# A change to a kernel

A Trainium2 kernel in raw Bass. Each change is traced through the code before it is run; then its result is given, and at the end why.

## The inputs

From the reference program:

~~~python
kernel_name = 'mk_hybrid_d1_jaxref_r8_67dea5'
~~~

The reference program's inputs, by name, type and shape:

~~~text
L0_attn_a_x: float32 [8, 512, 128]
L0_attn_a_Wi: float32 [128, 512]
L0_attn_a_bi: float32 [512]
L0_attn_a_Wx: float32 [256, 384]
L0_attn_a_bx: float32 [384]
L0_attn_a_Wdt: float32 [64, 256]
L0_attn_a_bdt: float32 [256]
L0_attn_a_A_log: float32 [256, 64]
L0_attn_a_Dp: float32 [256]
L0_attn_a_Wo: float32 [256, 128]
L0_attn_a_bo: float32 [128]
L0_attn_a_gamma: float32 [128]
L0_attn_a_beta: float32 [128]
L0_attn_b_Lambda_re: float32 [64]
L0_attn_b_Lambda_im: float32 [64]
L0_attn_b_B: float32 [64, 128, 2]
L0_attn_b_C: float32 [128, 64, 2]
L0_attn_b_D: float32 [128]
L0_attn_b_log_step: float32 [64, 1]
L0_ffn_Wg: float32 [128, 8]
L0_ffn_W1: float32 [8, 128, 256]
L0_ffn_W2: float32 [8, 128, 256]
L0_ffn_W3: float32 [8, 256, 128]
~~~

## The kernel

This version passes the check below. Parts that the changes do not touch are left out, as marked.

~~~python
from contextlib import ExitStack
import concourse.bass as bass
from concourse import mybir
ALU = mybir.AluOpType
ACT = mybir.ActivationFunctionType
F32 = mybir.dt.float32
BF16 = mybir.dt.bfloat16
I32 = mybir.dt.int32
AX_X = mybir.AxisListType.X
NB, L, D = 8, 512, 128
DI, NS = 256, 64
E, HID = 8, 256
TT = L // 128
PAIRS = DI // 2
HALF = PAIRS // 2
QUADS, PER_QUAD = 4, 16
EPS = 1e-5
LOWEST = -1e30
DUOS, DUO_HALF = PAIRS // 2, PAIRS // 4
# ... lines 20 to 30 stand in the diff
    return tile_at(m, 2 * e + 1) + 1 + Y_LAG
S5_AT = MOE_AT[1] + output_at(1, E - 1) + ADD_LAG + 1
# ... lines 33 to 45 stand in the diff
    (0, "H", "xnT"), (2, "G", "in0"), (3, "H", "in1"), (5, "G", "in2"), (6, "H", "in3"), (10, "G", "draw"),
    (11, "H", "Bp"), (12, "G", "C0"), (13, "H", "C1"), (16, "G", "dt0"), (17, "H", "dt1"))]
for _m, _s in MOE_AT.items():
    PE_STEPS += [(_s + tile_at(_m, _j), "post", "H", f"h{_m}_{_j}") for _j in range(2 * E)]
    PE_STEPS += [(_s + tile_at(_m, _j) + 1, "post", "G", f"g{_m}_{_j}") for _j in range(2 * E)]
    PE_STEPS += [(_s + output_at(_m, _e), "post", "Y", f"y{_m}_{_e}") for _e in range(E)]
PE_STEPS.sort(key=lambda s: (s[0], s[1] != "post"))
SLOT = {name: slot for slot, _, _, name in PE_STEPS}
BANK = {name: bank for _, _, bank, name in PE_STEPS}
# ... lines 55 to 59 left out
    return sorted([(MOE_AT[m], "lg", 0)] + [(MOE_AT[m] + tile_at(m, j), "h", j) for j in range(2 * E)]
                  + [(MOE_AT[m] + tile_at(m, j) + 1, "g", j) for j in range(2 * E)]
                  + [(MOE_AT[m] + output_at(m, e), "y", e) for e in range(E)], key=lambda s: s[0])
# ... lines 63 to 66 left out
class Turn:
    def __init__(self, b, pre, post, pres, posts):
        self.b, self.pre, self.post, self.pres, self.posts = b, pre, post, pres, posts
    def before(self, name):
        bank = BANK[name]
        steps = [s for s in PE_STEPS if s[2] == bank]
        per = {kind: sum(s[1] == kind for s in steps) for kind in ("pre", "post")}
        here = [s[3] for s in steps if (s[1] == "pre" and self.pre) or (s[1] == "post" and self.post)]
        return 1 + self.pres * per["pre"] + self.posts * per["post"] + here.index(name)
# ... lines 76 to 82 left out
def known(n, below):
    return isinstance(n, int) and n < below
def weave(pair, tasks):
    todo = [[t, next(t, None)] for t in tasks]
    for slot in range(PAIRS if pair else 0):
        pair(slot)
        for t in todo:
            while t[1] is not None and t[1] <= slot:
                t[1] = next(t[0], None)
    while any(t[1] is not None for t in todo):
        t = min((t for t in todo if t[1] is not None), key=lambda t: t[1])
        t[1] = next(t[0], None)
def hybrid_kernel(nc, x, Wi, bi, Wx, bx, Wdt, bdt, A_log, Dp, Wo, bo, gamma, beta, Lre, Lim, SB, SC, SD, log_step,
                  Wg, W1, W2, W3, c_ident, c_sel, c_wsum, c_rev, u_rows, out):
    d_rows = nc.dram_tensor("d_rows", (NB, DI, L), F32, kind="Internal").ap()
    b_rows = nc.dram_tensor("b_rows", (NB, NS, L), F32, kind="Internal").ap()
    with ExitStack() as ctx:
        def sb(name, shape, dt=F32):
            return ctx.enter_context(nc.sbuf_tensor(name, shape, dt))
        def sem(name):
            return ctx.enter_context(nc.semaphore(name))
# ... lines 104 to 109 left out
        hbi = sb("hbi", [128, 4]); bxd = sb("bxd", [NS, 1]); bxb = sb("bxb", [NS, 1]); bxc = sb("bxc", [128, 2])
        bdts = sb("bdts", [128, 2]); dps_ = sb("dps_", [128, 2]); bcs = sb("bcs", [128, 3, D])
# ... lines 112 to 115 left out
        cosT = sb("cosT", [128, L]); sinT = sb("sinT", [128, L]); rT = sb("rT", [128, L]); sdt = sb("sdt", [128, 1])
        xnew = sb("xnew", [128, TT, D]); xn = sb("xn", [128, TT, D]); xnT = sb("xnT", [128, L])
        th = sb("th", [128, 2, L]); vh = sb("vh", [128, 2, L]); spa, du, dl = th, th, vh
        xs = sb("xs", [128, 2, L]); sres = sb("sres", [128, 2, L])
        draw = sb("draw", [NS, L]); btmp = sb("btmp", [NS, L]); cm = sb("cm", [128, 2, L])
        dr = sb("dr", [128, 2, QUADS, L]); ur = sb("ur", [128, 2, QUADS, L]); br = sb("br", [128, PER_QUAD, L])
        cg = sb("cg", [128, 2, L]); xd = sb("xd", [128, 2, L]); resa = sb("resa", [128, TT, D])
# ... lines 123 to 130 stand in the diff
        bb, cc = nrm[0:NS, :, :], x1[:, 0:2, :].rearrange("p j (c n) -> p j c n", c=2)
        zt = [tq[:, 0, :], tq[:, 1, :], sq[:, 0, :], sq[:, 1, :]]
        yT = zt[2]
        banks = {n: ctx.enter_context(nc.psum_tensor("bank" + n, [128, 512], F32)) for n in "HGY"}
        da = [ctx.enter_context(nc.psum_tensor(f"da{j}", [128, 2, 512], F32)) for j in range(D_RING)]
        ys = ctx.enter_context(nc.psum_tensor("ys", [128, 512], F32))
        filled = {n: sem("filled" + n) for n in "HGY"}
# ... lines 138 to 159 stand in the diff
            weave(None, [pre_a(Turn(-1, True, False, 0, 0))])
            scan(Turn(0, True, False, 1, 0))
# ... lines 162 to 165 left out
        def tasks_of(t, pre_a, post, extra=()):
            return ([post(t)] if t.post else []) + ([pre_a(t)] if t.pre else []) + list(extra)
        @block.sync
        def _(sp):
            loaded = []
            def load(dst, src):
                loaded.append(sp.dma_start(dst, src).then_inc(loads if len(loaded) < EARLY_LOADS else late_loads, 16))
# ... lines 173 to 178 left out
            sp.dma_start(xnew[:, :, :], x[0].rearrange("(a p) c -> p a c", p=128)).then_inc(x_in, 16)
# ... lines 180 to 201 left out
            load(w3[:, :, :, :], W3.rearrange("e (k p) c -> p e k c", p=128))
            assert len(loaded) == EARLY_LOADS + LATE_LOADS
            def store_b(t):
                i = t.b + 1
# ... lines 206 to 214 stand in the diff
                sp.wait_ge(steps_stored[half], 32 * i + 32)
                sp.nop(nofuse=True)
                if not known(i, 1):
                    sp.wait_ge(decay_ready, PAIRS * (i - 1) + HALF * (half + 1))
                    sp.nop(nofuse=True)
                    sp.wait_ge(product_ready, DUOS * (i - 1) + DUO_HALF * (half + 1))
                    sp.nop(nofuse=True)
                for rows_, dst, landed in ((d_rows, dr, delta_in), (u_rows, ur, input_in)):
                    src = rows_[i, 128 * half:128 * half + 128, :].rearrange("(i q) t -> i (q t)", q=QUADS)
                    sp.dma_start(dst[:, half, :, :].rearrange("p q t -> p (q t)"), src.unsqueeze(1).to_broadcast([32, QUADS, QUADS * L])).then_inc(landed[half], 16)
            def load_b(i, chunk):
                sp.wait_ge(b_stored, 16 * i + 16)
                sp.nop(nofuse=True)
                if not known(i, 1):
                    sp.wait_ge(product_ready, DUOS * (i - 1) + DUO_HALF + 2 * PER_CHUNK * (chunk + 1))
                    sp.nop(nofuse=True)
                src = b_rows[i].rearrange("(j n) t -> j (n t)", j=QUADS)[:, PER_CHUNK * chunk * L:PER_CHUNK * (chunk + 1) * L]
                sp.dma_start(br[:, PER_CHUNK * chunk:PER_CHUNK * (chunk + 1), :].rearrange("p n t -> p (n t)"),
                             src.unsqueeze(0).to_broadcast([32, QUADS, PER_CHUNK * L])).then_inc(b_in[chunk], 16)
            def pre_a(t):
                i = t.b + 1
                first = known(t.b, 0)
                if not first:
                    yield PRE_AT - 14
                    sp.wait_ge(normed[0], 4 * i)
                    sp.nop(nofuse=True)
                    sp.dma_start(xnew[:, :, :], x[i].rearrange("(a p) c -> p a c", p=128)).then_inc(x_in, 16)
                yield SLOT["Bp"] + 4
                store_b(t)
                yield HALF + 18
# ... lines 245 to 255 stand in the diff
                    for chunk in (1, 2):
                        yield HALF + 18 + 16 * chunk
                        load_b(i, chunk)
            def post(t):
                c = t.b - 1
                yield 0
                if not known(c, 1):
                    sp.wait_ge(x_out, 16 * c)
                    sp.nop(nofuse=True)
                sp.dma_start(x1[:, :, :], x[c].rearrange("(a p) c -> p a c", p=128)).then_inc(residual_in, 16)
                yield PAIRS - 1
                sp.wait_ge(sequence_done, c + 1)
                sp.nop(nofuse=True)
                sp.dma_start(out[c].rearrange("(a p) c -> p a c", p=128), x1[:, :, :]).then_inc(x_out, 16)
            def scan(t):
                def pair(k):
# ... lines 272 to 283 left out
        def _(pe):
# ... lines 285 to 289 left out
            def turn_tiles(t, name, src):
                p = claim(t, name)
                for a in range(TT):
                    ins = nc.tensor.transpose(p[:, a * 128:(a + 1) * 128], src(a), ident[:, :])
# ... lines 294 to 298 left out
            nc.tensor.matmul(banks["H"][:, 0:3 * D], ones1, rows[:, :, :].rearrange("a n c -> a (n c)"),
                             start=True, stop=True).then_inc(rows_spread, 1)
            pe.wait_ge(setup_done, 1)
            def diagonal_setup():
                yield MATRICES_AT
                pe.wait_ge(late_loads, 16 * LATE_LOADS)
                pe.wait_ge(matrices_ready, 1)
                for j in range(4):
                    nc.tensor.transpose(banks["Y"][:, j * 64:(j + 1) * 64], bb[:, j, :], ident[0:64, 0:64])
                for j in range(2):
                    ins = nc.tensor.transpose(banks["Y"][:, 256 + j * 128:256 + (j + 1) * 128], cc[:, j, :, :].rearrange("h c p -> h (c p)"), ident[:, :])
                ins.then_inc(matrices_turned, 1)
            def pre_a(t):
                i = t.b + 1
                yield SLOT["xnT"]
                pe.wait_ge(normed[0], 4 * i + 4)
                turn_tiles(t, "xnT", lambda a: xn[:, a, :])
                for m in range(4):
                    yield SLOT[f"in{m}"]
                    p = claim(t, f"in{m}")
                    if m == 0:
                        pe.wait_ge(drained[BANK["xnT"]], t.before("xnT") + 1)
                    is_filled(t, f"in{m}", nc.tensor.matmul(p[:, :], wi[:, m * 128:(m + 1) * 128], xnT[:, :],
                                                            start=True, stop=True))
                for name, lhs in (("draw", lambda k: wx[:, k, 0:NS]), ("Bp", lambda k: wx[:, k, NS:2 * NS]),
                                  ("C0", lambda k: wx[:, k, 2 * NS:2 * NS + 128]),
                                  ("C1", lambda k: wx[:, k, 2 * NS + 128:2 * NS + 256])):
# ... lines 326 to 332 stand in the diff
                    is_filled(t, name, ins)
                for m in range(2):
                    yield SLOT[f"dt{m}"]
                    p = claim(t, f"dt{m}")
                    if m == 0:
                        pe.wait_ge(drained[BANK["draw"]], t.before("draw") + 1)
                    is_filled(t, f"dt{m}", nc.tensor.matmul(p[:, :], wdt[:, m * 128:(m + 1) * 128], draw[:, :],
                                                            start=True, stop=True))
            def moe(t, m):
# ... lines 342 to 344 left out
                pe.wait_ge(normed[lnk], 4 * c + 4)
                turn_tiles(t, f"x{2 * m - 1}T", lambda a: nrm[:, a, :])
                for slot, name, n in moe_pe(m):
                    yield slot
                    if name == "lg":
                        p = claim(t, f"lg{m}")
                        for a in range(TT):
                            ins = nc.tensor.matmul(p[:, a * E:(a + 1) * E], nT[:, a * 128:(a + 1) * 128], wg[:, :],
# ... lines 353 to 356 left out
                        is_filled(t, f"{name}{m}_{n}", nc.tensor.matmul(p[:, :], wt[:, n // 2, n % 2 * 128:n % 2 * 128 + 128],
                                                                        nT[:, :], start=True, stop=True))
# ... lines 359 to 364 stand in the diff
                                                       w3[:, n, k, :], start=(k == 0), stop=(k == 1))
                        is_filled(t, f"y{m}_{n}", ins)
            def post(t):
# ... lines 368 to 374 stand in the diff
                                               start=(k == 0), stop=(k == 1))
                is_filled(t, "z", ins)
                yield from moe(t, 1)
                yield SLOT["uT"]
                pe.wait_ge(normed[3], 4 * c + 4)
                turn_tiles(t, "uT", lambda a: nrm[:, a, :])
                yield SLOT["P1"]
                for k, name in enumerate(("P1", "P2")):
                    p = claim(t, name)
                    if k == 0:
                        pe.wait_ge(drained[BANK["uT"]], t.before("uT") + 1)
                    is_filled(t, name, nc.tensor.matmul(p[:, :], mb[:, k, :], nT[:, :], start=True, stop=True))
                yield SLOT["s5"]
# ... lines 388 to 394 stand in the diff
                turn_tiles(t, "s5t", lambda a: yT[:, a * 128:(a + 1) * 128])
                yield from moe(t, 2)
            def scan(t):
                def sum_states(group):
                    n, half = group % PER_QUAD, group // PER_QUAD
                    pe.wait_ge(scanned, DUOS * t.b + 2 * group + 2)
                    if n == 0 and not known(32 * t.b + group, 1):
                        pe.wait_ge(ys_taken, 2 * t.b + half)
                    for q in range(QUADS):
                        ins = nc.tensor.matmul(ys[32 * q:32 * q + 32, :], wsum[:, :], h[:, (2 * group + q // 2) % H_RING, q % 2, :],
                                               start=(n == 0), stop=(n == PER_QUAD - 1))
                    ins.then_inc(summed, 1)
                def pair(k):
# ... lines 408 to 416 left out
        def _(act):
            A = nc.scalar.activation
            def got(t, name):
                act.wait_ge(filled[BANK[name]], t.before(name) + 1)
                return banks[BANK[name]]
            def copy_out(t, name, dst, src=None, func=ACT.Copy, **kw):
                p = got(t, name)
                A(dst, p[:, :] if src is None else src(p), func, **kw).then_inc(drained[BANK[name]], 1)
            act.wait_ge(loads, 16 * EARLY_LOADS)
            A(al[:, :, :], al[:, :, :], ACT.Exp).then_inc(setup_a, 1)
            act.wait_ge(setup_done, 1)
            def diagonal_setup():
                yield 1
                act.wait_ge(late_loads, 16 * LATE_LOADS)
                A(s5w[:, 0:1], s5p[:, 2:3], ACT.Exp).then_inc(diagonal_a, 1)
                yield 8
                act.wait_ge(angles_ready, 1)
# ... lines 434 to 453 stand in the diff
                if not known(i, 1):
                    act.wait_ge(b_stored, 16 * i)
                    act.wait_ge(gate_ready, 2 * i)
                copy_out(t, "Bp", btmp[:, :], lambda p: p[0:NS, :], ACT.Identity, bias=bxb[:, 0:1])
                for m in range(2):
                    yield SLOT[f"C{m}"] + 1
                    copy_out(t, f"C{m}", cm[:, m, :], None, ACT.Identity, bias=bxc[:, m:m + 1])
# ... lines 461 to 469 stand in the diff
                yield SLOT["dt1"] + 4
                act.wait_ge(exp_ready, i + 1)
                A(spa[:, :, :], spa[:, :, :], ACT.Ln, bias=one_col[:, 0:1]).then_inc(log_ready, 1)
            def moe(t, m):
# ... lines 474 to 476 left out
                for j in range(2 * E):
                    yield SLOT[f"h{m}_{j}"] + 1
                    p = got(t, f"h{m}_{j}")
# ... lines 480 to 493 stand in the diff
                    duo = k // 2
                    if k % HALF == 0:
                        act.wait_ge(delta_in[half], 16 * t.b + 16)
                    if k % 2 == 0 and not known(DUOS * t.b + duo, D_RING):
# ... lines 498 to 537 stand in the diff
                        return
                    half, n, q = tile_of(k)
                    duo = k // 2
                    if k % HALF == 0:
                        pool.wait_ge(input_in[half], 16 * t.b + 16)
                    if half == 0 and k % (QUADS * PER_CHUNK) == 0:
                        pool.wait_ge(b_in[n // PER_CHUNK], 16 * t.b + 16)
# ... lines 545 to 551 stand in the diff
        @block.vector
        def _(v):
            V = nc.vector
            step = [0]
            def got(t, name):
                v.wait_ge(filled[BANK[name]], t.before(name) + 1)
                return banks[BANK[name]]
            def drain(name, ins):
                ins.then_inc(drained[BANK[name]], 1)
            def chain(ins):
                step[0] += 1
                ins.then_inc(setup_chain, 1)
                v.wait_ge(setup_chain, step[0])
# ... lines 565 to 576 left out
            chain(V.tensor_copy(bcs[:, :, :].rearrange("p n c -> p (n c)"), banks["H"][:, 0:3 * D]))
# ... lines 578 to 580 left out
            def diagonal_setup():
# ... lines 582 to 654 left out
                chain(V.tensor_scalar(rT[:, :], cosT[:, :], 0.0, er, ALU.mult, ALU.add))
                yield MATRICES_AT + 2
                v.wait_ge(matrices_turned, 1)
# ... lines 658 to 664 stand in the diff
                v.wait_ge(stats_ready[k], 4 * i + 4)
                v.nop(nofuse=True)
                for a in range(TT):
# ... lines 668 to 703 stand in the diff
            def take_sums(b, half, t, at):
                yield at
# ... lines 706 to 766 stand in the diff
                for slot, name, n in moe_v(m):
                    yield slot
                    if name == "h":
                        p = got(t, f"h{m}_{n}")
                        v.wait_ge(hidden_tanh_ready, 4 * E * c + 2 * E * (m - 1) + n + 1)
                        drain(f"h{m}_{n}", V.scalar_tensor_tensor(sq[:, n % 2, :], tq[:, n % 2, :], 1.0, p[:, :],
                                                                  ALU.add, ALU.mult))
                    elif name == "g":
                        p = got(t, f"g{m}_{n}")
                        v.wait_ge(drained[BANK[f"h{m}_{n}"]], t.before(f"h{m}_{n}") + 1)
                        if n >= 4:
                            v.wait_ge(filled["Y"], t.before(f"y{m}_{n // 2 - 2}") + 1)
# ... lines 779 to 789 stand in the diff
                        drain(f"y{m}_{n}", ins)
                v.wait_ge(added, n0 + (TT - 1) * E)
                v.wait_ge(drained["Y"], t.before(f"y{m}_{E - 1}") + 1)
            def post(t):
                c = t.b - 1
                yield from take_sums(c, 1, t, 2)
                yield SLOT["z"] + 2
                p = got(t, "z")
                v.wait_ge(res_ready, c + 1)
# ... lines 799 to 833 stand in the diff
                yield SLOT["s5t"] + 1
# ... lines 835 to 841 stand in the diff
                def pair(k):
                    if k % 2 == 0:
                        return
                    duo = k // 2
                    v.wait_ge(decay_ready, PAIRS * t.b + k + 1)
                    v.wait_ge(product_ready, DUOS * t.b + duo + 1)
                    if not known(DUOS * t.b + duo, H_RING):
                        v.wait_ge(summed, DUO_HALF * t.b + (duo - H_RING) // 2 + 1)
                    V.tensor_tensor_scan(h[:, duo % H_RING, :, :].rearrange("p a t -> p (a t)"),
# ... lines 851 to 857 stand in the diff
        'L0_attn_a_A_log', 'L0_attn_a_Dp', 'L0_attn_a_Wo', 'L0_attn_a_bo', 'L0_attn_a_gamma', 'L0_attn_a_beta',
# ... lines 859 to 883 left out
~~~

## The check

Each version is built for the chip and then run in the instruction-level simulator with its race detector on. The run must end, and the outputs must be finite and agree with the reference within bounds. A version can fail by a data race, a semaphore race, a deadlock, NaN or inf, wrong values, a read of memory that it has not written, or a refusal by the build. The simulator fills memory that was never written with NaN and refuses most reads of bytes that still belong to an earlier tile. The race detector takes semaphore waits and drains, with what follows from them, as order. Queue order serves between TensorE's matmuls and transposes, except in the row-tile case below; on another engine it does not order a compute instruction's write after an earlier compute instruction's read, whatever the distance. It also counts as data races, when nothing orders them, two engines on one PSUM bank and 32-partition quadrant, reads included; two matmuls from different row tiles of one tiling mode into one bank and quadrant; and two Pool instructions in which different Q7 cores both read or both write the same 16 partitions, the cores being counted from each operand's start partition. A wait on an engine's compute instruction covers its earlier compute instructions. Most reads of SBUF or PSUM bytes last written under another tensor's name are refused, padding included.

## Change 1, to the kernel above

~~~diff
--- before.py
+++ after.py
@@ -20,11 +20,11 @@
 D_RING, W_RING, H_RING = 2, 3, 4
 CHUNKS, PER_CHUNK = 4, 4
 SUM_AT = 6
-Y_LAG = 5
+Y_LAG = 4
 ADD_LAG = 1
 PI = 3.141592653589793
-MOE_AT = {1: 22, 2: 91}
-QUARTER_SLOTS = {1: 8, 2: 8}
+MOE_AT = {1: 26, 2: 92}
+QUARTER_SLOTS = {1: 7, 2: 7}
 def tile_at(m, j):
     return QUARTER_SLOTS[m] * j // 4
 def output_at(m, e):
@@ -33,13 +33,14 @@
 GATES_AT, RES_AT = 24, 36
 MATRICES_AT = 46
 PRE_AT = 61
-LN_AT = [PRE_AT - 8, 7, 13, S5_AT, MOE_AT[2] - 9]
-RSTD_LAG, NORM_LAG = 3, 5
-ROUTE = 17
+LN_AT = [PRE_AT - 8, 7, 17, S5_AT, MOE_AT[2] - 10]
+RSTD_LAG, NORM_LAG = 4, 6
+ROUTE = 14
 EARLY_LOADS, LATE_LOADS = 20, 15
+GAP_TILE = 2
 PE_STEPS = [
     (5, "post", "Y", "z"), (MOE_AT[1] - 1, "post", "Y", "x1T"), (MOE_AT[1], "post", "Y", "lg1"),
-    (S5_AT + 7, "post", "Y", "uT"), (S5_AT + 10, "post", "H", "P1"), (S5_AT + 10, "post", "G", "P2"),
+    (S5_AT + 8, "post", "Y", "uT"), (S5_AT + 10, "post", "H", "P1"), (S5_AT + 10, "post", "G", "P2"),
     (S5_AT + 17, "post", "H", "s5"), (S5_AT + 20, "post", "Y", "s5t"),
     (MOE_AT[2] - 2, "post", "Y", "x3T"), (MOE_AT[2], "post", "Y", "lg2"),
 ] + [(PRE_AT + _n, "pre", _b, _name) for _n, _b, _name in (
@@ -123,8 +124,8 @@
         w = sb("w", [128, W_RING, 2, L]); h = sb("h", [128, H_RING, 2, L])
         y3 = sb("y3", [128, 2, L])
         z = sb("z", [128, TT, D]); x1 = sb("x1", [128, TT, D]); nrm = sb("nrm", [128, TT, D]); nT = sb("nT", [128, L])
-        bst = sb("bst", [128, 5, TT, 6]); bag = sb("bag", [128, 5, TT, 2]); var = sb("var", [128, 5, TT]); rs = sb("rs", [128, 5, TT])
-        lg = sb("lg", [128, TT, E]); rt = sb("rt", [128, 8, TT, E]); rc = sb("rc", [128, 8, TT])
+        bst = sb("bst", [128, 5, TT, 6]); bag = sb("bag", [128, 5, TT, 2]); var = sb("var", [128, 5, TT]); rs = sb("rs", [128, 5, TT]); nm = sb("nm", [128, 5, TT])
+        lg = sb("lg", [128, TT, E]); rt = sb("rt", [128, 6, TT, E]); rc = sb("rc", [128, 4, TT])
         tq = sb("tq", [128, 2, L]); sq = sb("sq", [128, 2, L]); aq = sb("aq", [128, 4, L])
         rows, ones1 = aq[0:1, 0, 0:3 * D].rearrange("a (n c) -> a n c", n=3), aq[0:1, 1, 0:128]
         sbt, sct = z[0:NS, 0:2, :].rearrange("p a c -> p (a c)").rearrange("p (h j) -> p h j", j=2), z[:, 2, :].rearrange("p (n j) -> p n j", j=2)
@@ -138,22 +139,22 @@
         drained = {n: sem("drained" + n) for n in "HGY"}
         loads = sem("loads"); late_loads = sem("late_loads"); x_in = sem("x_in"); residual_in = sem("residual_in"); x_out = sem("x_out")
         ones_ready = sem("ones_ready"); angles_ready = sem("angles_ready"); matrices_ready = sem("matrices_ready")
-        setup_done = sem("setup_done"); setup_chain = sem("setup_chain"); rows_spread = sem("rows_spread")
+        setup_done = sem("setup_done"); outputs_scaled = sem("outputs_scaled"); setup_chain = sem("setup_chain"); rows_spread = sem("rows_spread")
         matrices_turned = sem("matrices_turned"); setup_a = sem("setup_a"); diagonal_a = sem("diagonal_a")
         steps_stored = [sem("steps_stored0"), sem("steps_stored1")]; b_stored = sem("b_stored")
         delta_in = [sem("delta_in0"), sem("delta_in1")]; input_in = [sem("input_in0"), sem("input_in1")]
         b_in = [sem(f"b_in{c}") for c in range(CHUNKS)]
         decay_ready = sem("decay_ready"); product_ready = sem("product_ready")
         scanned = sem("scanned"); summed = sem("summed"); ys_taken = sem("ys_taken")
-        gate_ready = sem("gate_ready"); direct_ready = sem("direct_ready"); c_ready = sem("c_ready"); res_ready = sem("res_ready")
+        gate_ready = sem("gate_ready"); skip_ready = sem("skip_ready"); direct_ready = sem("direct_ready"); c_ready = sem("c_ready"); res_ready = sem("res_ready")
         stats_ready = [sem(f"stats_ready{k}") for k in range(5)]; moments_ready = [sem(f"moments_ready{k}") for k in range(5)]; variance_ready = [sem(f"variance_ready{k}") for k in range(5)]
         rstd_ready = [sem(f"rstd_ready{k}") for k in range(5)]; normed = [sem(f"normed{k}") for k in range(5)]
-        tanh_ready = sem("tanh_ready"); silu_ready = sem("silu_ready"); abs_ready = sem("abs_ready"); exp_ready = sem("exp_ready"); log_ready = sem("log_ready")
-        steps_ready = sem("steps_ready")
-        gated_ready = sem("gated_ready"); scaled_ready = sem("scaled_ready"); x1_ready = sem("x1_ready"); shifted_ready = sem("shifted_ready")
-        gap_ready = sem("gap_ready"); gap_exp_ready = sem("gap_exp_ready"); routed = sem("routed")
+        tanh_ready = sem("tanh_ready"); biased_ready = sem("biased_ready"); abs_ready = sem("abs_ready"); relu_ready = sem("relu_ready"); exp_ready = sem("exp_ready"); log_ready = sem("log_ready")
+        inputs_ready = sem("inputs_ready")
+        sums_gated = sem("sums_gated"); scaled_ready = sem("scaled_ready"); x1_ready = sem("x1_ready"); shifted_ready = sem("shifted_ready")
+        gap_ready = sem("gap_ready"); gap_tanh_ready = sem("gap_tanh_ready"); routed = sem("routed")
         hidden_tanh_ready = sem("hidden_tanh_ready"); added = sem("added")
-        turned_ready = sem("turned_ready"); diagonal_scanned = sem("diagonal_scanned"); real_ready = sem("real_ready"); imaginary_ready = sem("imaginary_ready")
+        sin_ready = sem("sin_ready"); turned_ready = sem("turned_ready"); diagonal_scanned = sem("diagonal_scanned"); real_ready = sem("real_ready")
         sequence_done = sem("sequence_done")
         block = ctx.enter_context(nc.Block())
         def turns(eng, pre_a, scan, post):
@@ -206,9 +207,13 @@
                 sp.wait_ge(drained[BANK["Bp"]], t.before("Bp") + 1)
                 sp.nop(nofuse=True)
                 sp.dma_start(b_rows[i], btmp[:, :]).then_inc(b_stored, 16)
-            def store_steps(i, half):
+            def store_steps(t, half):
+                i = t.b + 1
                 for n, rows_ in enumerate((d_rows, u_rows)):
-                    sp.wait_ge(steps_ready, 4 * i + 2 * half + n + 1)
+                    if n == 0:
+                        sp.wait_ge(drained[BANK[f"dt{half}"]], t.before(f"dt{half}") + 1)
+                    else:
+                        sp.wait_ge(inputs_ready, 2 * i + half + 1)
                     sp.nop(nofuse=True)
                     sp.dma_start(rows_[i, 128 * half:128 * half + 128, :].rearrange("(i q) t -> q i t", q=QUADS), (dl, du)[n][:, half, :]).then_inc(steps_stored[half], 16)
             def load_steps(i, half):
@@ -245,11 +250,11 @@
                 for chunk in range(CHUNKS if first else 1):
                     load_b(i, chunk)
                 yield SLOT["dt1"] + 10
-                store_steps(i, 0)
+                store_steps(t, 0)
                 yield SLOT["dt1"] + 12
                 load_steps(i, 0)
                 yield SLOT["dt1"] + 14
-                store_steps(i, 1)
+                store_steps(t, 1)
                 if first:
                     load_steps(i, 1)
                 else:
@@ -326,7 +331,8 @@
                     yield SLOT[name]
                     p = claim(t, name)
                     if name == "draw":
-                        pe.wait_ge(silu_ready, 4 * i + 2)
+                        for m in range(2):
+                            pe.wait_ge(drained[BANK[f"in{m}"]], t.before(f"in{m}") + 1)
                     o = p[0:NS, :] if name in ("draw", "Bp") else p[:, :]
                     for k in range(2):
                         ins = nc.tensor.matmul(o, lhs(k), xs[:, k, :], start=(k == 0), stop=(k == 1))
@@ -359,6 +365,8 @@
                     else:
                         p = claim(t, f"y{m}_{n}")
                         pe.wait_ge(drained[BANK[f"g{m}_{2 * n + 1}"]], t.before(f"g{m}_{2 * n + 1}") + 1)
+                        if n == 0:
+                            pe.wait_ge(outputs_scaled, 1)
                         for a in range(TT):
                             for k in range(2):
                                 ins = nc.tensor.matmul(p[:, a * 128:(a + 1) * 128], aq[:, (2 * n + k) % 4, a * 128:(a + 1) * 128],
@@ -368,7 +376,7 @@
                 c = t.b - 1
                 yield SLOT["z"]
                 p = claim(t, "z")
-                pe.wait_ge(gated_ready, 2 * c + 2)
+                pe.wait_ge(ys_taken, 2 * c + 2)
                 for a in range(TT):
                     for k in range(2):
                         ins = nc.tensor.matmul(p[:, a * 128:(a + 1) * 128], y3[:, k, a * 128:(a + 1) * 128], wo[:, k, :],
@@ -388,7 +396,7 @@
                 p = claim(t, "s5")
                 pe.wait_ge(real_ready, c + 1)
                 nc.tensor.matmul(p[:, :], mc[:, 0, :], zt[0], start=True, stop=False)
-                pe.wait_ge(imaginary_ready, c + 1)
+                pe.wait_ge(drained[BANK["P2"]], t.before("P2") + 1)
                 is_filled(t, "s5", nc.tensor.matmul(p[:, :], mc[:, 1, :], zt[1], start=False, stop=True))
                 yield SLOT["s5t"]
                 pe.wait_ge(drained[BANK["s5"]], t.before("s5") + 1)
@@ -434,20 +442,25 @@
                 A(s5w[:, 3:4], s5w[:, 2:3], ACT.Exp).then_inc(diagonal_a, 1)
                 A(s5w[:, 6:7], s5w[:, 4:5], ACT.Sin).then_inc(diagonal_a, 1)
                 A(s5w[:, 7:8], s5w[:, 5:6], ACT.Sin).then_inc(diagonal_a, 1)
+            def normalize(k, i, at, src, dst):
+                yield at + NORM_LAG
+                act.wait_ge(rstd_ready[k], 3 * i + 3)
+                for a in range(TT):
+                    A(dst[:, a, :], src[:, a, :], ACT.Identity, bias=nm[:, k, a:a + 1], scale=rs[:, k, a:a + 1]).then_inc(normed[k], 1)
             def pre_a(t):
                 i = t.b + 1
+                yield from normalize(0, i, LN_AT[0], xnew, xn)
                 yield SLOT["xnT"] + 1
                 copy_out(t, "xnT", xnT[:, :])
                 for m in range(4):
                     yield SLOT[f"in{m}"] + 1
                     p = got(t, f"in{m}")
                     if m >= 2:
-                        act.wait_ge(silu_ready, 4 * i + m - 1)
+                        act.wait_ge(drained[BANK[f"in{m - 2}"]], t.before(f"in{m - 2}") + 1)
                     elif not known(i, 1):
                         act.wait_ge(steps_stored[m], 32 * i)
                     A(th[:, m % 2, :], p[:, :], ACT.Tanh, bias=hbi[:, m:m + 1], scale=0.5).then_inc(tanh_ready, 1)
-                    A(vh[:, m % 2, :], p[:, :], ACT.Identity, bias=hbi[:, m:m + 1], scale=0.5)\
-                        .then_inc(drained[BANK[f"in{m}"]], 1)
+                    A(p[:, :], p[:, :], ACT.Identity, bias=hbi[:, m:m + 1], scale=0.5).then_inc(biased_ready, 1)
                 yield SLOT["draw"] + 1
                 copy_out(t, "draw", draw[:, :], lambda p: p[0:NS, :], ACT.Identity, bias=bxd[:, 0:1])
                 yield SLOT["Bp"] + 1
@@ -461,9 +474,9 @@
                 for m in range(2):
                     yield SLOT[f"dt{m}"] + 1
                     p = got(t, f"dt{m}")
-                    if m == 0:
-                        act.wait_ge(silu_ready, 4 * i + 4)
+                    act.wait_ge(drained[BANK[f"in{m + 2}"]], t.before(f"in{m + 2}") + 1)
                     A(spa[:, m, :], p[:, :], ACT.Abs, bias=bdts[:, m:m + 1]).then_inc(abs_ready, 1)
+                    A(p[:, :], p[:, :], ACT.Relu, bias=bdts[:, m:m + 1]).then_inc(relu_ready, 1)
                 yield SLOT["dt1"] + 2
                 act.wait_ge(abs_ready, 2 * i + 2)
                 A(spa[:, :, :], spa[:, :, :], ACT.Exp, scale=-1.0).then_inc(exp_ready, 1)
@@ -480,14 +493,26 @@
                     if j >= 2:
                         act.wait_ge(drained[BANK[f"h{m}_{j - 2}"]], t.before(f"h{m}_{j - 2}") + 1)
                     A(tq[:, j % 2, :], p[:, :], ACT.Tanh, scale=0.5).then_inc(hidden_tanh_ready, 1)
-                    if j == 2:
+                    if j == GAP_TILE:
                         act.wait_ge(gap_ready, 2 * c + m)
-                        A(rc[:, 5, :], rc[:, 4, :], ACT.Exp).then_inc(gap_exp_ready, 1)
+                        A(rc[:, 2, :], rc[:, 3, :], ACT.Tanh, scale=0.5).then_inc(gap_tanh_ready, 1)
             def post(t):
+                c = t.b - 1
+                yield from normalize(1, c, LN_AT[1], z, nrm)
+                yield from normalize(2, c, LN_AT[2], x1, nrm)
                 yield from moe(t, 1)
+                yield from normalize(3, c, LN_AT[3], x1, nrm)
                 yield SLOT["uT"] + 1
                 copy_out(t, "uT", nT[:, :])
+                yield from normalize(4, c, LN_AT[4], x1, nrm)
                 yield from moe(t, 2)
+            def skips(t):
+                b = t.b
+                for half in range(2):
+                    yield GATES_AT + 3 * half
+                    if half == 0 and not known(b, 1):
+                        act.wait_ge(ys_taken, 2 * b)
+                    A(xd[:, half, :], xs[:, half, :], ACT.Copy, scale=dps_[:, half:half + 1]).then_inc(skip_ready, 1)
             def scan(t):
                 def pair(k):
                     half, n, q = tile_of(k)
@@ -498,40 +523,65 @@
                         act.wait_ge(scanned, DUOS * t.b + duo - D_RING + 1)
                     A(da[duo % D_RING][:, k % 2, 1:L], dr[:, half, q, 1:L], ACT.Exp,
                       scale=nega[:, QUADS * half + q, n:n + 1]).then_inc(decay_ready, 1)
-                weave(pair, tasks_of(t, pre_a, post, [diagonal_setup()] if known(t.b, 1) else []))
+                weave(pair, [skips(t)] + tasks_of(t, pre_a, post, [diagonal_setup()] if known(t.b, 1) else []))
             turns(act, pre_a, scan, post)
         @block.gpsimd
         def _(pool):
+            G = nc.gpsimd
             def rstd(k, i, at):
                 yield at
                 pool.wait_ge(variance_ready[k], i + 1)
-                nc.gpsimd.tensor_tensor(rs[:, k, :], var[:, k, :], mhalf[:, :], ALU.pow).then_inc(rstd_ready[k], 1)
+                G.tensor_tensor(rs[:, k, :], var[:, k, :], mhalf[:, :], ALU.pow).then_inc(rstd_ready[k], 1)
+                pool.wait_ge(rstd_ready[k], 3 * i + 1)
+                G.tensor_tensor(nm[:, k, :], bag[:, k, :, 0], rs[:, k, :], ALU.mult).then_inc(rstd_ready[k], 1)
+                pool.wait_ge(rstd_ready[k], 3 * i + 2)
+                G.tensor_scalar(nm[:, k, :], nm[:, k, :], -1.0, None, ALU.mult).then_inc(rstd_ready[k], 1)
             pool.wait_ge(loads, 16 * EARLY_LOADS)
+            pool.wait_ge(late_loads, 16 * LATE_LOADS)
+            flat3 = w3[:, :, :, :].rearrange('p e k c -> p (e k c)')
+            G.tensor_scalar(flat3, flat3, 0.25, None, ALU.mult).then_inc(outputs_scaled, 1)
             pool.wait_ge(setup_done, 1)
             def pre_a(t):
-                yield from rstd(0, t.b + 1, LN_AT[0] + RSTD_LAG)
+                i = t.b + 1
+                yield from rstd(0, i, LN_AT[0] + RSTD_LAG)
+                for half in range(2):
+                    yield SLOT["dt1"] + 11 + 2 * half
+                    if half == 0:
+                        for m in range(4):
+                            pool.wait_ge(drained[BANK[f"in{m}"]], t.before(f"in{m}") + 1)
+                    pool.wait_ge(drained[BANK[f"dt{half}"]], t.before(f"dt{half}") + 1)
+                    G.tensor_tensor(du[:, half, :], dl[:, half, :], xs[:, half, :], ALU.mult).then_inc(inputs_ready, 1)
             def post(t):
                 c = t.b - 1
                 yield from rstd(1, c, LN_AT[1] + RSTD_LAG)
                 pool.wait_ge(residual_in, 16 * c + 16)
-                nc.gpsimd.tensor_tensor(x1[:, :, :], x1[:, :, :], bcs[:, 2:3, :].to_broadcast([128, TT, D]), ALU.add).then_inc(shifted_ready, 1)
-                for k in range(2, 5):
-                    yield from rstd(k, c, LN_AT[k] + RSTD_LAG)
+                G.tensor_tensor(x1[:, :, :], x1[:, :, :], bcs[:, 2:3, :].to_broadcast([128, TT, D]), ALU.add).then_inc(shifted_ready, 1)
+                yield LN_AT[1] + NORM_LAG + 3
+                pool.wait_ge(normed[1], 4 * c + 4)
+                G.tensor_tensor(nrm[:, :, :], nrm[:, :, :], bcs[:, 1:2, :].to_broadcast([128, TT, D]), ALU.mult).then_inc(scaled_ready, 1)
+                pool.wait_ge(scaled_ready, c + 1)
+                pool.wait_ge(shifted_ready, c + 1)
+                G.tensor_tensor(x1[:, :, :], nrm[:, :, :], x1[:, :, :], ALU.add).then_inc(x1_ready, 1)
+                yield from rstd(2, c, LN_AT[2] + RSTD_LAG)
+                yield from rstd(3, c, LN_AT[3] + RSTD_LAG)
+                yield from rstd(4, c, LN_AT[4] + RSTD_LAG)
             def gates(t):
                 b = t.b
                 for half in range(2):
-                    yield GATES_AT + 2 + 3 * half
+                    yield GATES_AT + 3 + 3 * half
                     if half == 0:
                         if not known(b, 1):
-                            pool.wait_ge(gated_ready, 2 * b)
-                        pool.wait_ge(silu_ready, 4 * b + 4)
+                            pool.wait_ge(ys_taken, 2 * b)
                         pool.wait_ge(c_ready, b + 1)
-                    nc.gpsimd.tensor_tensor(cg[:, half, :], cm[:, half, :], sres[:, half, :], ALU.mult).then_inc(gate_ready, 1)
+                    G.tensor_tensor(cg[:, half, :], cm[:, half, :], sres[:, half, :], ALU.mult).then_inc(gate_ready, 1)
+                    yield GATES_AT + 4 + 3 * half
+                    pool.wait_ge(skip_ready, 2 * b + half + 1)
+                    G.tensor_tensor(xd[:, half, :], xd[:, half, :], sres[:, half, :], ALU.mult).then_inc(direct_ready, 1)
                 yield RES_AT
                 if t.post:
                     pool.wait_ge(x1_ready, b)
                 pool.wait_ge(normed[0], 4 * b + 4)
-                nc.gpsimd.tensor_tensor(resa[:, :, :], xn[:, :, :], bcs[:, 0:1, :].to_broadcast([128, TT, D]), ALU.add).then_inc(res_ready, 1)
+                G.tensor_tensor(resa[:, :, :], xn[:, :, :], bcs[:, 0:1, :].to_broadcast([128, TT, D]), ALU.add).then_inc(res_ready, 1)
             def scan(t):
                 def pair(k):
                     if k % 2:
@@ -545,7 +595,7 @@
                     freed = before_in_ring(duo, W_RING)
                     if not known(DUOS * t.b + freed, 0):
                         pool.wait_ge(scanned, DUOS * t.b + freed + 1)
-                    nc.gpsimd.tensor_tensor(w[:, duo % W_RING, :, :], ur[:, half, q:q + 2, :],
+                    G.tensor_tensor(w[:, duo % W_RING, :, :], ur[:, half, q:q + 2, :],
                                             br[:, n:n + 1, :].to_broadcast([128, 2, L]), ALU.mult).then_inc(product_ready, 1)
                 weave(pair, [gates(t)] + tasks_of(t, pre_a, post))
             turns(pool, pre_a, scan, post)
@@ -658,7 +708,7 @@
                 chain(V.tensor_copy(mb[:, :, :].rearrange("p n c -> p (n c)"), banks["Y"][:, 0:256]))
                 chain(V.tensor_copy(mc[:, :, :].rearrange("p n c -> p (n c)"), banks["Y"][:, 256:512]))
                 v.sem_inc(drained["Y"], 1)
-            def layer_norm(k, i, at, src, dst):
+            def moments(k, i, at, src):
                 yield at
                 for a in range(TT):
                     ins = V.bn_stats(bst[:, k, a, :], src[:, a, :]).then_inc(stats_ready[k], 1)
@@ -668,36 +718,25 @@
                     ins = V.bn_aggr(bag[:, k, a, :], bst[:, k, a, :]).then_inc(moments_ready[k], 1)
                 v.wait_ge(moments_ready[k], 4 * i + 4)
                 V.tensor_scalar(var[:, k, :], bag[:, k, :, 1], EPS, None, ALU.add).then_inc(variance_ready[k], 1)
-                yield at + NORM_LAG
-                v.wait_ge(rstd_ready[k], i + 1)
-                for a in range(TT):
-                    V.tensor_scalar(dst[:, a, :], src[:, a, :], bag[:, k, a, 0:1], rs[:, k, a:a + 1],
-                                    ALU.subtract, ALU.mult).then_inc(normed[k], 1)
             def pre_a(t):
                 i = t.b + 1
                 yield LN_AT[0]
                 v.wait_ge(x_in, 16 * i + 16)
-                yield from layer_norm(0, i, LN_AT[0], xnew, xn)
+                yield from moments(0, i, LN_AT[0], xnew)
                 for m in range(4):
                     yield SLOT[f"in{m}"] + 2
+                    if m == 0 and not known(i, 1):
+                        v.wait_ge(gate_ready, 2 * i)
+                        v.wait_ge(direct_ready, 2 * i)
                     v.wait_ge(tanh_ready, 4 * i + m + 1)
-                    v.wait_ge(drained[BANK[f"in{m}"]], t.before(f"in{m}") + 1)
+                    v.wait_ge(biased_ready, 4 * i + m + 1)
                     dst = xs[:, m, :] if m < 2 else sres[:, m - 2, :]
-                    V.scalar_tensor_tensor(dst, th[:, m % 2, :], 1.0, vh[:, m % 2, :], ALU.add, ALU.mult).then_inc(silu_ready, 1)
+                    drain(f"in{m}", V.scalar_tensor_tensor(dst, th[:, m % 2, :], 1.0, banks[BANK[f"in{m}"]][:, :], ALU.add, ALU.mult))
                 for m in range(2):
-                    yield SLOT[f"dt{m}"] + 2
-                    p = got(t, f"dt{m}")
-                    v.wait_ge(abs_ready, 2 * i + m + 1)
-                    drain(f"dt{m}", V.tensor_scalar(dl[:, m, :], p[:, :], bdts[:, m:m + 1], 0.0, ALU.add, ALU.max))
-                for half in range(2):
-                    yield SLOT["dt1"] + 7 + 2 * half
+                    yield SLOT["dt1"] + 7 + 2 * m
+                    v.wait_ge(relu_ready, 2 * i + m + 1)
                     v.wait_ge(log_ready, i + 1)
-                    v.wait_ge(drained[BANK[f"dt{half}"]], t.before(f"dt{half}") + 1)
-                    V.tensor_tensor(dl[:, half, :], dl[:, half, :], spa[:, half, :], ALU.add).then_inc(steps_ready, 1)
-                    yield SLOT["dt1"] + 8 + 2 * half
-                    v.wait_ge(steps_ready, 4 * i + 2 * half + 1)
-                    v.wait_ge(silu_ready, 4 * i + half + 1)
-                    V.tensor_tensor(du[:, half, :], dl[:, half, :], xs[:, half, :], ALU.mult).then_inc(steps_ready, 1)
+                    drain(f"dt{m}", V.tensor_tensor(dl[:, m, :], spa[:, m, :], banks[BANK[f"dt{m}"]][:, :], ALU.add))
                 for m in range(2):
                     v.wait_ge(drained[BANK[f"C{m}"]], t.before(f"C{m}") + 1)
                 v.sem_inc(c_ready, 1)
@@ -706,61 +745,51 @@
                 v.wait_ge(summed, PAIRS // 4 * b + HALF // 4 * (half + 1))
                 v.wait_ge(gate_ready, 2 * b + half + 1)
                 v.wait_ge(direct_ready, 2 * b + half + 1)
-                if not known(2 * b + half, 1):
-                    v.wait_ge(gated_ready, 2 * b + half)
                 if half == 0 and t.post:
                     v.wait_ge(filled[BANK["z"]], t.before("z") + 1)
-                V.tensor_tensor(y3[:, half, :], ys[:, :], cg[:, half, :], ALU.mult).then_inc(ys_taken, 1)
+                V.tensor_tensor(ys[:, :], ys[:, :], cg[:, half, :], ALU.mult).then_inc(sums_gated, 1)
                 yield at + 1
-                v.wait_ge(ys_taken, 2 * b + half + 1)
-                V.tensor_tensor(y3[:, half, :], y3[:, half, :], xd[:, half, :], ALU.add).then_inc(gated_ready, 1)
-            def pre_b(t):
-                b = t.b
-                yield GATES_AT
-                v.wait_ge(silu_ready, 4 * b + 4)
-                for half in range(2):
-                    if half:
-                        yield GATES_AT + 3
-                    V.scalar_tensor_tensor(xd[:, half, :], xs[:, half, :], dps_[:, half:half + 1], sres[:, half, :],
-                                           ALU.mult, ALU.mult).then_inc(direct_ready, 1)
+                v.wait_ge(sums_gated, 2 * b + half + 1)
+                V.tensor_tensor(y3[:, half, :], ys[:, :], xd[:, half, :], ALU.add).then_inc(ys_taken, 1)
             def routing(t, m):
                 c = t.b - 1
                 yield SLOT[f"lg{m}"] + 1
                 p = got(t, f"lg{m}")
-                drain(f"lg{m}", V.tensor_copy(lg[:, :, :].rearrange("p a e -> p (a e)"), p[:, 0:TT * E]))
-                v.wait_ge(drained[BANK[f"lg{m}"]], t.before(f"lg{m}") + 1)
                 done = [0]
                 r0 = ROUTE * (2 * c + m - 1)
                 def link(ins):
                     done[0] += 1
                     ins.then_inc(routed, 1)
                     v.wait_ge(routed, r0 + done[0])
-                R = lambda n: rt[:, n, :, :]
-                def bc(n):
-                    return rc[:, n, :].unsqueeze(2).to_broadcast([128, TT, E])
+                def R(n):
+                    if n in (1, 3, 5):
+                        return rt[:, n, :, :]
+                    return p[:, TT * E * (n + 1):TT * E * (n + 2)].rearrange("p (a e) -> p a e", e=E)
+                largest = [rc[:, 0, :], p[:, 256:256 + TT], rc[:, 1, :]]
+                spread = lambda ap: ap.unsqueeze(2).to_broadcast([128, TT, E])
                 revb = rev[:, :].unsqueeze(1).to_broadcast([128, TT, E])
-                src = lg[:, :, :]
+                logits = p[:, 0:TT * E].rearrange("p (a e) -> p a e", e=E)
+                src = logits
                 for n in range(2):
-                    link(V.tensor_reduce(rc[:, n, :], src, AX_X, ALU.max))
-                    link(V.tensor_tensor(R(0), src, bc(n), ALU.is_equal))
+                    link(V.tensor_reduce(largest[n], src, AX_X, ALU.max))
+                    link(V.tensor_tensor(R(0), src, spread(largest[n]), ALU.is_equal))
                     link(V.tensor_tensor(R(0), R(0), revb, ALU.mult))
                     yield SLOT[f"lg{m}"] + 2 + 2 * n
-                    link(V.tensor_reduce(rc[:, 2 + n, :], R(0), AX_X, ALU.max))
-                    link(V.tensor_tensor(R(1 + n), R(0), bc(2 + n), ALU.is_equal))
+                    link(V.tensor_reduce(largest[2], R(0), AX_X, ALU.max))
+                    link(V.tensor_tensor(R(1 + n), R(0), spread(largest[2]), ALU.is_equal))
                     if n == 0:
-                        link(V.scalar_tensor_tensor(R(3), R(1), LOWEST, lg[:, :, :], ALU.mult, ALU.add))
+                        link(V.scalar_tensor_tensor(R(3), R(1), LOWEST, logits, ALU.mult, ALU.add))
                         src = R(3)
                         yield SLOT[f"lg{m}"] + 3
-                V.tensor_tensor(rc[:, 4, :], rc[:, 1, :], rc[:, 0, :], ALU.subtract).then_inc(gap_ready, 1)
+                V.tensor_tensor(rc[:, 3, :], largest[1], largest[0], ALU.subtract).then_inc(gap_ready, 1)
+                link(V.tensor_tensor(R(4), R(2), R(1), ALU.subtract))
+                link(V.tensor_tensor(R(5), R(2), R(1), ALU.add))
                 yield SLOT[f"lg{m}"] + 6
-                v.wait_ge(gap_exp_ready, 2 * c + m)
-                link(V.tensor_scalar(rc[:, 6, :], rc[:, 5, :], 1.0, 2.0, ALU.add, ALU.mult))
-                link(V.reciprocal(rc[:, 6, :], rc[:, 6, :]))
-                link(V.tensor_tensor(rc[:, 7, :], rc[:, 6, :], rc[:, 5, :], ALU.mult))
-                link(V.tensor_tensor(R(4), R(1), bc(6), ALU.mult))
-                link(V.tensor_tensor(R(5), R(2), bc(7), ALU.mult))
-                link(V.tensor_tensor(R(4), R(4), R(5), ALU.add))
-                assert done[0] == ROUTE
+                v.wait_ge(gap_tanh_ready, 2 * c + m)
+                link(V.tensor_tensor(R(4), R(4), spread(rc[:, 2, :]), ALU.mult))
+                drain(f"lg{m}", V.tensor_tensor(rt[:, 0, :, :], R(4), R(5), ALU.add))
+                v.wait_ge(drained[BANK[f"lg{m}"]], t.before(f"lg{m}") + 1)
+                assert done[0] == ROUTE, done[0]
             def moe_tiles(t, m):
                 c = t.b - 1
                 n0 = (TT - 1) * E * (2 * c + m - 1)
@@ -779,11 +808,13 @@
                         drain(f"g{m}_{n}", V.tensor_tensor(aq[:, n % 4, :], sq[:, n % 2, :], p[:, :], ALU.mult))
                     else:
                         p = got(t, f"y{m}_{n}")
+                        if n == 0:
+                            v.wait_ge(drained[BANK[f"lg{m}"]], t.before(f"lg{m}") + 1)
                         if n >= 1:
                             v.wait_ge(added, n0 + (TT - 1) * n)
                             v.wait_ge(drained["Y"], t.before(f"y{m}_{n - 1}") + 1)
                         for a in range(TT):
-                            ins = V.scalar_tensor_tensor(x1[:, a, :], p[:, a * 128:(a + 1) * 128], rt[:, 4, a, n:n + 1],
+                            ins = V.scalar_tensor_tensor(x1[:, a, :], p[:, a * 128:(a + 1) * 128], rt[:, 0, a, n:n + 1],
                                                          x1[:, a, :], ALU.mult, ALU.add)
                             if a < TT - 1:
                                 ins.then_inc(added, 1)
@@ -799,35 +830,29 @@
                 drain("z", V.tensor_tensor(z[:, :, :].rearrange("p a c -> p (a c)"), p[:, :],
                                            resa[:, :, :].rearrange("p a c -> p (a c)"), ALU.add))
                 v.wait_ge(drained[BANK["z"]], t.before("z") + 1)
-                yield from layer_norm(1, c, LN_AT[1], z, nrm)
-                yield LN_AT[1] + NORM_LAG + 1
-                v.wait_ge(normed[1], 4 * c + 4)
-                V.tensor_tensor(nrm[:, :, :], nrm[:, :, :], bcs[:, 1:2, :].to_broadcast([128, TT, D]), ALU.mult).then_inc(scaled_ready, 1)
-                yield LN_AT[1] + NORM_LAG + 1
-                v.wait_ge(scaled_ready, c + 1)
-                v.wait_ge(shifted_ready, c + 1)
-                V.tensor_tensor(x1[:, :, :], nrm[:, :, :], x1[:, :, :], ALU.add).then_inc(x1_ready, 1)
+                yield from moments(1, c, LN_AT[1], z)
+                yield LN_AT[2]
                 v.wait_ge(x1_ready, c + 1)
-                yield from layer_norm(2, c, LN_AT[2], x1, nrm)
+                yield from moments(2, c, LN_AT[2], x1)
                 yield from both(moe_tiles(t, 1), routing(t, 1))
                 flat = lambda ap: ap[:, :, :].rearrange("p a c -> p (a c)")
-                yield from layer_norm(3, c, LN_AT[3], x1, nrm)
+                yield from moments(3, c, LN_AT[3], x1)
                 yield SLOT["P1"] + 1
                 p1, p2 = got(t, "P1"), got(t, "P2")
                 drain("P1", V.tensor_tensor(zt[2], p1[:, :], cosT[:, :], ALU.mult))
-                drain("P2", V.tensor_tensor(zt[3], p2[:, :], sinT[:, :], ALU.mult))
+                V.tensor_tensor(p2[:, :], p2[:, :], sinT[:, :], ALU.mult).then_inc(sin_ready, 1)
                 yield SLOT["P1"] + 2
                 v.wait_ge(drained[BANK["P1"]], t.before("P1") + 1)
-                v.wait_ge(drained[BANK["P2"]], t.before("P2") + 1)
-                V.tensor_tensor(zt[2], zt[2], zt[3], ALU.add).then_inc(turned_ready, 1)
+                v.wait_ge(sin_ready, c + 1)
+                V.tensor_tensor(p2[:, :], zt[2], p2[:, :], ALU.add).then_inc(turned_ready, 1)
                 yield SLOT["P1"] + 3
                 v.wait_ge(turned_ready, c + 1)
-                V.tensor_tensor_scan(zt[3], rT[:, :], zt[2], 0.0, ALU.mult, ALU.add).then_inc(diagonal_scanned, 1)
+                V.tensor_tensor_scan(p2[:, :], rT[:, :], p2[:, :], 0.0, ALU.mult, ALU.add).then_inc(diagonal_scanned, 1)
                 yield SLOT["P1"] + 4
                 v.wait_ge(diagonal_scanned, c + 1)
-                V.tensor_tensor(zt[0], zt[3], cosT[:, :], ALU.mult).then_inc(real_ready, 1)
+                V.tensor_tensor(zt[0], p2[:, :], cosT[:, :], ALU.mult).then_inc(real_ready, 1)
                 yield SLOT["P1"] + 5
-                V.tensor_tensor(zt[1], zt[3], sinT[:, :], ALU.mult).then_inc(imaginary_ready, 1)
+                drain("P2", V.tensor_tensor(zt[1], p2[:, :], sinT[:, :], ALU.mult))
                 yield SLOT["s5"] + 1
                 p = got(t, "s5")
                 drain("s5", V.scalar_tensor_tensor(yT[:, :], nT[:, :], sdt[:, 0:1], p[:, :], ALU.mult, ALU.add))
@@ -835,7 +860,7 @@
                 p = got(t, "s5t")
                 drain("s5t", V.tensor_tensor(flat(x1), flat(x1), p[:, :], ALU.add))
                 v.wait_ge(drained[BANK["s5t"]], t.before("s5t") + 1)
-                yield from layer_norm(4, c, LN_AT[4], x1, nrm)
+                yield from moments(4, c, LN_AT[4], x1)
                 yield from both(moe_tiles(t, 2), routing(t, 2))
                 v.sem_inc(sequence_done, 1)
             def scan(t):
@@ -851,7 +876,7 @@
                                          da[duo % D_RING][:, :, :].rearrange("p a t -> p (a t)"),
                                          w[:, duo % W_RING, :, :].rearrange("p a t -> p (a t)"), 0.0,
                                          ALU.mult, ALU.add).then_inc(scanned, 1)
-                weave(pair, [pre_b(t), take_sums(t.b, 0, t, HALF + SUM_AT - 1)]
+                weave(pair, [take_sums(t.b, 0, t, HALF + SUM_AT - 1)]
                       + tasks_of(t, pre_a, post, [diagonal_setup()] if known(t.b, 1) else []))
             turns(v, pre_a, scan, post)
 _INS = ['L0_attn_a_x', 'L0_attn_a_Wi', 'L0_attn_a_bi', 'L0_attn_a_Wx', 'L0_attn_a_bx', 'L0_attn_a_Wdt', 'L0_attn_a_bdt',
~~~

### Trace

1. Hunks in diff order.
- Constants: `Y_LAG` 4, `MOE_AT` 26/92, `QUARTER_SLOTS` 7, `ROUTE` 14, new `GAP_TILE`, LN lags and uT slot moved.
- Buffers: `nm` added (5 x 4 floats), `rt` cut to 6 planes, `rc` to 4.
- Semaphores renamed or added: `outputs_scaled`, `skip_ready`, `biased_ready`, `relu_ready`, `inputs_ready`, `sums_gated`, `gap_tanh_ready`, `sin_ready`.
- SP: `store_steps` waits on `drained` of dt and on `inputs_ready`.
- PE: the waits of draw, z and s5 are replaced, and y0 gains a wait on `outputs_scaled`.
- ACT: `normalize` moves here, plus `skips`; the in tiles and dt tiles are rewritten in place in banks H/G.
- Pool: rstd chain with `nm`, w3 scaling, `du`, norm scaling, `xd` product.
- Vector: `moments`, in and dt drains reading PSUM, `ys` gated in place, routing partly in bank Y, P2 chain in place.

2. Routing arithmetic. Links: n=0 gives 6 (max, equal, mult, max, equal, masked), n=1 gives 5, then `R(4)`, `R(5)` and the spread product: 14, equal to `ROUTE`. The old pair of weights was 0.5·w. The new one is `R(4)·t + R(5)`, which is 1∓t = 2w with t = tanh(gap/2); times the 0.25 put on w3 this is again 0.5·w. Values agree.

3. Two PSUM operands on Vector? `R(0)`, `R(2)`, `R(4)` and `largest[1]` lie in bank Y. `R(4)=R(2)-R(1)` has one PSUM input; `spread(largest[1])` meets `R(3)`, which is SBUF; the masked step takes `R(1)` and `logits`; the last takes `R(4)` and `R(5)`. Columns: `R(4)` ends at 192, `largest[1]` sits at 256 to 259, so no overlap. All writes are fp32. Legal.

4. Can bank Y be taken by y0 before routing ends? The drain of `lg{m}` now sits on the final `rt[:, 0]` write, and V's y0 waits `v.wait_ge(drained[BANK[f"lg{m}"]], ...)`. The body of `claim` is left out, though `before` counts one bank's users in order. y0 is at offset tile_at(1)+1+4 = 6 and routing's last yield is also offset 6. ACT meets `gap_ready` at j=2, slot offset 3+1 = 4, and V issues the gap at offset 4. The printed slots give no cycle.

5. Aliases `spa, du, dl = th, th, vh`. ACT's Tanh of turn i waits `steps_stored[m]` 32·i before reusing `th`, and V's `dl` write comes behind `tanh_ready`, so the earlier DMA reads are finished. ACT's Abs over `th[m]` waits `drained` of in{m+2}, which covers V's last read of `th`. Pool's `du[half]` waits `drained` of dt{half}, which covers V's read of `spa[half]`. That line closes it.

6. `xd`, `xs`, `sres`. ACT writes `xd` after `ys_taken` 2·b, so V's reads are over. Pool multiplies after `skip_ready`. V rewrites `xs` at m=0 only after `gate_ready` 2i and `direct_ready` 2i; the latter also covers ACT's skip read (through `skip_ready`) and Pool's earlier `du` read.

7. The ACT in tiles. For turn i=0, m=0, bank G:
`A(th[:, m % 2, :], p[:, :], ACT.Tanh, ...).then_inc(tanh_ready, 1)`
`A(p[:, :], p[:, :], ACT.Identity, ...).then_inc(biased_ready, 1)`.
The first reads all 512 columns of bank G; the second writes the same 512 columns. The former second instruction only read the bank and wrote `vh`, so two reads met there. Now it is a write after an earlier read on ScalarE. Does a wait stand between them? The waits of this tile (`filled`, and `drained` of in{m-2} or `steps_stored`) all precede the Tanh. `tanh_ready` is waited on by V only, never by ACT. No wait separates the pair.

8. Could queue order close it? The Trainium skill says ScalarE's queue is strict FIFO, but it also says of back-to-back ACTIVATEs that they overlap by about 93 ns, so issue order does not show completion of the first one's reads. The check states that only TensorE's queue order serves, and that on another engine a write after an earlier read is unordered whatever the distance. `weave` cannot supply a wait either: there is no yield between the two statements. The pair is emitted back to back for m=0 to 3 on every pre turn, first in the prologue `Turn(-1, True, False, 0, 0)`.

9. The dt tiles have the same shape: `A(spa[:, m, :], p[:, :], ACT.Abs, ...)` and then `A(p[:, :], p[:, :], ACT.Relu, ...)`. ACT's wait on `abs_ready` comes only at `SLOT["dt1"] + 2`, after both Relu writes. For dt1 nothing stands between its read and its write.

10. The other in-place PSUM writes. `ys = ys * cg` is one instruction, and its reader waits `sums_gated`. The P2 chain waits `sin_ready`, `turned_ready` and `diagonal_scanned`; each in-place writer there follows a waited producer, and the last readers are followed by the drain. Routing goes through `link`; the unlinked gap read of `largest` is followed by linked instructions before any rewrite. These close, which shows the ACT pairs to be the exception.

11. Pool's chain. `rs`, then `nm`, then `nm` negated: the last two wait `rstd_ready` at 3i+1 and 3i+2, and ACT waits 3i+3. `nm` is written before it is read. w3 scaling waits both load semaphores and PE waits `outputs_scaled`. In the norm chain `nrm` waits `normed[1]` and the add waits `scaled_ready` and `shifted_ready`. No fault.

12. Weighing: no printed hang, illegal operand or value error appears. The unordered Tanh read and Identity write of one bank on ScalarE arise in the first prologue tile on every schedule, and Abs/Relu repeats them. The forecast is a data race reported at the in0 tile.

Verdict before the run: it fails with a data race (chance of passing: 7 in 100).

### Result

The version deadlocked.

~~~text
DeadlockException: Deadlock detected!
simulate(): machine quiescent with 8 timeline(s) still parked — deadlock:
  Core 0: ACT waits for PE, PE waits for DVE, DVE waits for ACT.
  The program has branches, so an instruction said to be still to come may never run.
  Core 0: ACT is stuck at I-2984 (Activation, kernel.py:432): filledG (Sem101) is 30 and must be >= 31. PE I-733 (Matmult, kernel.py:363) adds 1 on each pass of its loop, and PE is stuck in that loop at I-1079; 103 more instructions would add to it.
  Core 0: PE is stuck at I-1079 (EventSemaphore, just before kernel.py:338): drainedG (Sem104) is 29 and must be >= 30. DVE I-5322 (TensorTensor, kernel.py:808) adds 1 on each pass of its loop, and DVE is stuck in that loop at I-5930; 103 more instructions would add to it.
  Core 0: DVE is stuck at I-5930 (RegisterAlu, just before kernel.py:875): decay_ready (Sem132) is 201 and must be >= 202. ACT I-2624 (Activation, kernel.py:524) adds 1 on each pass of its loop, and ACT is stuck in that loop at I-2984; 255 more instructions would add to it.
  Core 0: SP is stuck at I-243 (EventSemaphore, just before kernel.py:209): drainedH (Sem103) is 33 and must be >= 34. ACT I-2911 (Activation, kernel.py:432) adds 1 on each pass of its loop, and ACT is stuck in that loop at I-2984; 107 more instructions would add to it.
  Core 0: PL is stuck at I-4119 (TensorTensor, kernel.py:598): scanned (Sem134) is 100 and must be >= 101. D
~~~

## Trying a fix

The printed message, cut after Pool's wait, closes one cycle in turn 1. PE holds for `drainedG` 30 to claim "draw" at slot 71; 29 ended with "in2", so P2 is missing. ACT, at slot 72, waits `filledG` 31 for "draw", having issued decays through pair 72: 128 + 73 = 201. DVE needs 202 for pair 73, yet the change moved `drain("P2", ...)` to `SLOT["P1"] + 5` = 74. With P2 in bank G ahead of "draw" and these slots, P2 must be drained before DVE's pair 73. Keeping the chain in place and ending it at slot 72 supplies that; an SBUF copy would undo its purpose. The dt0 and dt1 drains, at 85 and 87, precede their banks' next claims, at 93 and 92. Separately, steps 7 and 9 hold under the check's rule, so both ACT rewrites receive waits.

~~~diff
--- before.py
+++ after.py
@@ -461,4 +461,5 @@
                         act.wait_ge(steps_stored[m], 32 * i)
                     A(th[:, m % 2, :], p[:, :], ACT.Tanh, bias=hbi[:, m:m + 1], scale=0.5).then_inc(tanh_ready, 1)
+                    act.wait_ge(tanh_ready, 4 * i + m + 1)
                     A(p[:, :], p[:, :], ACT.Identity, bias=hbi[:, m:m + 1], scale=0.5).then_inc(biased_ready, 1)
                 yield SLOT["draw"] + 1
@@ -477,4 +478,5 @@
                     act.wait_ge(drained[BANK[f"in{m + 2}"]], t.before(f"in{m + 2}") + 1)
                     A(spa[:, m, :], p[:, :], ACT.Abs, bias=bdts[:, m:m + 1]).then_inc(abs_ready, 1)
+                    act.wait_ge(abs_ready, 2 * i + m + 1)
                     A(p[:, :], p[:, :], ACT.Relu, bias=bdts[:, m:m + 1]).then_inc(relu_ready, 1)
                 yield SLOT["dt1"] + 2
@@ -849,8 +851,8 @@
                 v.wait_ge(turned_ready, c + 1)
                 V.tensor_tensor_scan(p2[:, :], rT[:, :], p2[:, :], 0.0, ALU.mult, ALU.add).then_inc(diagonal_scanned, 1)
-                yield SLOT["P1"] + 4
+                yield SLOT["P1"] + 3
                 v.wait_ge(diagonal_scanned, c + 1)
                 V.tensor_tensor(zt[0], p2[:, :], cosT[:, :], ALU.mult).then_inc(real_ready, 1)
-                yield SLOT["P1"] + 5
+                yield SLOT["P1"] + 3
                 drain("P2", V.tensor_tensor(zt[1], p2[:, :], sinT[:, :], ALU.mult))
                 yield SLOT["s5"] + 1
~~~

DVE now drains P2 with pair 71 as its last scan, needing no decay beyond those ACT issues before its "draw" wait. The added waits name ACT's own preceding instruction, with exact counts of four and two per turn, so they cannot close a cycle. Bank order and all totals stay. The remaining risk is a fault first reached in the second expert block or in a later turn, or a hazard resting on left-out lines. Chance of passing: 77 in 100.

The patched version passed the check.

The pass confirms that draining P2 at slot 72 removes the hang; it does not show that the two waits on `tanh_ready` and `abs_ready` were needed. The patched version was not run on a chip. The patch cures the cycle and keeps the chain in place. It gives up the spread of the scan and two products over three slots. The body of `claim` is left out, but the message prints PE's wait for `drainedG` to reach 30, and `t.before("draw")` in turn 1 gives that count: 1, plus 10 from two earlier pre turns, plus 19 for the gate tiles, "in0", "in2" and "P2".

## Why change 1 failed

The rule comes from the code and the message: in-order queues whose waits form a cycle stop for good. Before the change, `drain("P2", ...)` stood on the product written into `zt[3]`, one slot after the claim, ahead of the pairs whose decays ACT issues behind its wait for "draw". The same cycle should hang a chip: the Trainium skill's page on debugging hangs lists unsatisfiable semaphore waits as a cause of hangs (not run).

The trace in hindsight. Step 10 is where the fault was missed. Its ordering claims hold, but it passed the P2 chain because it "waits `sin_ready`, `turned_ready` and `diagonal_scanned`", which tests ordering of accesses only. How long bank G stays claimed was not checked against `PE_STEPS`; step 4 asked that question for bank Y alone. Step 12's "no printed hang" therefore fails.

Steps 7 to 9 found no wait between the ACT read and the in-place write of one bank, which is true of the printed code. Step 12 and the verdict forecast from it a data race at the in0 tile. The run was stopped by the deadlock in turn 1, after the prologue's Tanh/Identity and Abs/Relu pairs, and its printed part names no race. The patched version puts a wait inside each pair, so its pass does not settle whether the check would have refused them without one. Neither run settles what a chip does with them.

To carry over. When a change keeps a PSUM bank as in-place scratch and drains it later, list that bank's next claim and the slot of the new drain. Then check that no engine stalled behind that claim must first feed the engine that performs the drain.
